# Transformer layers with attention, routed experts and a state-space convolution

A Trainium2 kernel in raw Bass, and a series of changes to it. Each change is traced through the code, then its result is given.

The kernel keeps the activations `x_all`, a normalised copy `nx_all` and its transpose `nxT_all` in SBUF and runs its stages one after another, each inside its own `nc.Block()`. Many stages loop over `G` = 16 groups of `TG` = 4 batch entries, with two-slot buffers chosen by `u` and PSUM banks taken from `ps`. SP issues the loads and stores, Pool stages operands, PE multiplies and transposes, ACT evaluates functions and copies out of PSUM, and DVE does the remaining elementwise work. Order comes from semaphores wrapped in `Signal`, whose `base` counts all steps of earlier stages and whose `upto(n, r)` gives the threshold of step `n` in round `r`. `base` starts at 1, and `prime_signals` raises every semaphore by one step to match.

## The inputs

The reference program's inputs, by name, type and shape:

~~~text
x: float32 [64, 128, 128]
ctx_768: float32 [64, 120, 96]
mask_BxS_bf1: bool [64, 128]
mask_BxS2_bf1: bool [64, 120]
g_xattn: float32 [4]
g_ffn: float32 [4]
L0_xattn_Wq: float32 [128, 128]
L0_xattn_bq: float32 [128]
L0_xattn_Wk: float32 [96, 128]
L0_xattn_bk: float32 [128]
L0_xattn_Wv: float32 [96, 128]
L0_xattn_bv: float32 [128]
L0_xattn_Wo: float32 [128, 128]
L0_xattn_bo: float32 [128]
L0_ffn_rW1: float32 [64, 128]
L0_ffn_rb1: float32 [64]
L0_ffn_ln_g: float32 [64]
L0_ffn_ln_b: float32 [64]
L0_ffn_rW2: float32 [8, 64]
L0_ffn_rb2: float32 [8]
L0_ffn_qW: float32 [8, 128, 128]
L0_ffn_qb: float32 [8, 128]
L0_ffn_kW: float32 [8, 128, 128]
L0_ffn_kb: float32 [8, 128]
L0_ffn_vW: float32 [8, 128, 128]
L0_ffn_vb: float32 [8, 128]
L0_ffn_oW: float32 [8, 128, 128]
L0_ffn_ob: float32 [8, 128]
L1_xattn_Wq: float32 [128, 128]
L1_xattn_Wk: float32 [96, 128]
L1_xattn_Wv: float32 [96, 128]
L1_xattn_W_film_in: float32 [128, 256]
L1_xattn_b_film_in: float32 [256]
L1_xattn_W_film_out: float32 [128, 256]
L1_xattn_b_film_out: float32 [256]
L1_xattn_g_norm_in: float32 [128]
L1_xattn_b_norm_in: float32 [128]
L1_xattn_g_norm_out: float32 [128]
L1_xattn_b_norm_out: float32 [128]
L1_xattn_g_ffn: float32 [128]
L1_xattn_b_ffn: float32 [128]
L1_xattn_W1: float32 [128, 512]
L1_xattn_b1: float32 [512]
L1_xattn_W2: float32 [512, 128]
L1_xattn_b2: float32 [128]
L1_xattn_log_dt: float32 [128]
L1_xattn_A_re: float32 [128, 64]
L1_xattn_A_im: float32 [128, 64]
L1_xattn_C_re: float32 [128, 64]
L1_xattn_C_im: float32 [128, 64]
L1_xattn_D_skip: float32 [128]
L1_xattn_mod_gate: float32 []
L1_ffn_router_w: float32 [128, 8]
L1_ffn_router_b: float32 [8]
L1_ffn_routed_w1: float32 [8, 128, 64]
L1_ffn_routed_w3: float32 [8, 128, 64]
L1_ffn_routed_w2: float32 [8, 64, 128]
L1_ffn_shared_w1: float32 [2, 128, 64]
L1_ffn_shared_w3: float32 [2, 128, 64]
L1_ffn_shared_w2: float32 [2, 64, 128]
L2_xattn_Wq: float32 [128, 1024]
L2_xattn_Wk: float32 [96, 1024]
L2_xattn_Wv: float32 [96, 1024]
L2_xattn_Wo: float32 [1024, 128]
L2_xattn_bo: float32 [128]
L2_ffn_W_router: float32 [128, 8]
L2_ffn_W_gate: float32 [8, 128, 256]
L2_ffn_b_gate: float32 [8, 256]
L2_ffn_W_up: float32 [8, 128, 256]
L2_ffn_b_up: float32 [8, 256]
L2_ffn_W_out: float32 [8, 256, 128]
L2_ffn_b_out: float32 [8, 128]
L3_xattn_w_q: float32 [128, 1024]
L3_xattn_w_kv: float32 [96, 2048]
L3_xattn_w_out: float32 [1024, 128]
L3_xattn_b_out: float32 [128]
L3_ffn_wg: float32 [128, 8]
L3_ffn_w_gate: float32 [8, 128, 512]
L3_ffn_w_down: float32 [8, 512, 128]
~~~

## The kernel

This version passes the check below. Parts that the changes do not touch are left out, as marked.

~~~python
from contextlib import ExitStack
import concourse.bass as bass
from concourse import mybir
ALU = mybir.AluOpType
ACT = mybir.ActivationFunctionType
F32 = mybir.dt.float32
I32 = mybir.dt.int32
U8 = mybir.dt.uint8
X = mybir.AxisListType.X
ds = bass.ds
P = 128
B = 64
NK = 120
CK = 96
TG = 4
G = B // TG
EPS = 1e-5
NEG = -3e38
TAKEN = -3.3e38
MAGIC = 12582912.0
SIGNALS = """
    dma_landed act_step dve_step centred squared squares_summed
    rooted staged turned copied stored routed
    routes_taken x_ready scores_made max_found exp_done probs_turned
    outputs_made sums_inverted outputs_scaled outputs_turned y_made y_added
    gates_copied scores_clipped ones_column_set h1_made h3_made h1_activated
    hidden_in_sbuf chosen shifted counted dma_stored angles_ready
    sines_done kernel_ready setup_step scores_masked probs_averaged c_made
    c_in_sbuf film_made film_read outs_taken_act outs_taken_dve pool_step
    probsT_in_sbuf outputsT_in_sbuf q_made k_made v_made q_in_sbuf k_in_sbuf v_in_sbuf taps_landed_0 taps_landed_1
""".split()
FROM_DMA = ("dma_landed", "dma_stored", "taps_landed_0", "taps_landed_1")
class Signal:
    def __init__(self, sem, step=1):
        self.sem, self.step, self.base, self.per = sem, step, 1, 0
    def stage(self, per, rounds=1):
        self.base += self.per
        self.each, self.per = per, per * rounds
        return self
    def upto(self, n, r=0):
        return (self.base + n) * self.step + r * (self.each * self.step)
class Chain:
    def __init__(self, eng, steps):
        self.eng, self.steps, self.n = eng, steps, 0
    def __call__(self, instruction, r=0):
        self.n += 1
        instruction.then_inc(self.steps.sem, 1)
        self.eng.wait_ge(self.steps.sem, self.steps.upto(self.n, r))
    def end_round(self):
        assert self.n == self.steps.each, (self.n, self.steps.each)
        self.n = 0
class Kernel:
    def __init__(self, nc, dram, ctx):
        self.nc, self.d, self.ctx = nc, dram, ctx
        self.events = {n: Signal(ctx.enter_context(nc.semaphore(n)), 16 if n in FROM_DMA else 1) for n in SIGNALS}
        self.names = {}
        sb = self.sb
        self.x_all = sb("x_all", [P, B, P])
        self.nx_all = sb("nx_all", [P, B, P])
        self.nxT_all = sb("nxT_all", [P, B * P])
        self.ident = sb("ident", [P, P])
        self.ones = sb("ones", [P, P])
        self.cols = sb("cols", [P, 16])
        self.rank = sb("rank", [P, 8])
        self.tg = sb("tg", [P, 8])
        self.ps = ctx.enter_context(nc.psum_tensor("ps", [P, 8, 512], F32))
    def sb(self, name, shape, dt=F32, ctx=None):
        self.names[name] = self.names.get(name, 0) + 1
        name = f"{name}_{self.names[name]}" if self.names[name] > 1 else name
        return (ctx or self.ctx).enter_context(self.nc.sbuf_tensor(name, shape, dt))
    def sig(self, name, per, rounds=1, step=1):
        return self.events[name].stage(per, rounds)
def bc(ap, shape):
    return ap.to_broadcast(shape)
def rounds(eng, outer=1):
    if outer == 1:
        with eng.Fori(0, G // 2) as i:
            for u in range(2):
                yield 0, 2 * i + u, u, 2 * i + u
    else:
        with eng.Fori(0, outer) as e:
            with eng.Fori(0, G // 2) as i:
                for u in range(2):
                    yield e, e * G + 2 * i + u, u, 2 * i + u
def gate_arrays(k, ctx):
    k.logits = k.sb("logits", [P, B, 8], ctx=ctx)
    k.gates = k.sb("gates", [P, 10, B], ctx=ctx)
def prime_signals(k):
    with k.nc.Block() as block:
        @block.sync
        def _(sp):
            for s in k.events.values():
                sp.sem_inc(s.sem, s.step)
def load_inputs(k):
    nc, d = k.nc, k.d
    n = 8
    landed = k.sig("dma_landed", n)
    step = k.sig("act_step", 1)
    made = k.sig("pool_step", 1)
    with nc.Block() as block:
        @block.sync
        def _(sp):
            for q in range(4):
                s = slice(16 * q, 16 * q + 16)
                sp.dma_start(k.x_all[:, s, :], d["x"][s].rearrange("b s c -> s b c")).then_inc(landed.sem, 16)
            sp.dma_start(k.ident[:, :], d["ident"]).then_inc(landed.sem, 16)
            sp.dma_start(k.ones[:, :], d["ones"]).then_inc(landed.sem, 16)
            sp.dma_start(k.cols[:, :], d["cols"]).then_inc(landed.sem, 16)
            sp.dma_start(k.tg[:, :], d["g_rows"].partition_broadcast(P)).then_inc(landed.sem, 16)
        @block.gpsimd
        def _(pool):
            pool.iota(k.rank_i[:, :], [[-1, 8]], base=8, channel_multiplier=0).then_inc(made.sem, 1)
            pool.wait_ge(made.sem, made.upto(1))
            pool.tensor_copy(k.rank[:, :], k.rank_i[:, :])
        @block.scalar
        def _(act):
            act.wait_ge(landed.sem, landed.upto(n))
            act.activation(k.tg[:, :], k.tg[:, :], ACT.Tanh).then_inc(step.sem, 1)
            act.wait_ge(step.sem, step.upto(1))
def layer_norm(k, src, dst, n):
    nc = k.nc
    Q = 4
    BQ = B // Q
    with ExitStack() as ctx:
# ... lines 125 to 132 left out
        with nc.Block() as block:
            @block.vector
            def _(dve):
                link = Chain(dve, chain)
                link(dve.tensor_reduce(total[:, :], src[:, :, :n], X, ALU.add))
                link(dve.tensor_scalar(mean[:, :], total[:, :], 1.0 / n, None, ALU.mult))
                for q in range(Q):
                    s = slice(BQ * q, BQ * (q + 1))
                    dve.tensor_tensor(dst[:, s, :n], src[:, s, :n], bc(mean[:, s].unsqueeze(2), [P, BQ, n]),
                                      ALU.subtract).then_inc(centred.sem, 1)
                for q in range(Q):
                    dve.wait_ge(squared.sem, squared.upto(q + 1))
                    dve.tensor_reduce(total[:, BQ * q:BQ * (q + 1)], sq[:, q % 2], X, ALU.add).then_inc(summed.sem, 1)
                dve.wait_ge(rooted.sem, rooted.upto(1))
                link(dve.reciprocal(rstd[:, :], mean[:, :]))
                for q in range(Q):
                    s = slice(BQ * q, BQ * (q + 1))
                    link(dve.tensor_tensor(dst[:, s, :n], dst[:, s, :n], bc(rstd[:, s].unsqueeze(2), [P, BQ, n]),
                                           ALU.mult))
                link(dve.tensor_copy(total[:, 0:1], rstd[:, 0:1]))
            @block.scalar
            def _(act):
                for q in range(Q):
                    act.wait_ge(centred.sem, centred.upto(q + 1))
                    if q >= 2:
                        act.wait_ge(summed.sem, summed.upto(q - 1))
                    act.activation(sq[:, q % 2], dst[:, BQ * q:BQ * (q + 1), :n], ACT.Square).then_inc(squared.sem, 1)
                act.wait_ge(summed.sem, summed.upto(Q))
                act.activation(mean[:, :], total[:, :], ACT.Sqrt, bias=k.cols[:, 0:1],
                               scale=1.0 / n).then_inc(rooted.sem, 1)
def transpose_rows(k, router=None):
    nc = k.nc
    with ExitStack() as ctx:
        rows = k.sb("tr_rows", [P, 2, TG, P], ctx=ctx)
        cols = k.sb("tr_cols", [P, 2, TG * P], ctx=ctx)
        staged = k.sig("staged", 1, G)
        turned = k.sig("turned", 1, G)
        copied = k.sig("copied", 1, G)
        stored = k.sig("stored", 1, G)
        if router:
            routed = k.sig("routed", 1, G)
            taken = k.sig("routes_taken", 1, G)
            loaded = k.sig("dma_landed", 2)
            w_dram, b_dram, W, target = router
            w = k.sb("tr_w", [P, W], ctx=ctx)
            b = k.sb("tr_b", [P, W], ctx=ctx)
        with nc.Block() as block:
            if router:
                @block.sync
                def _(sp):
                    sp.dma_start(w[:, :], w_dram).then_inc(loaded.sem, 16)
                    sp.dma_start(b[:, :], b_dram.partition_broadcast(P)).then_inc(loaded.sem, 16)
            @block.gpsimd
            def _(pool):
                for _, r, u, g in rounds(pool):
                    if u == 0:
                        pool.wait_ge(turned.sem, turned.upto(0, r))
                    pool.tensor_copy(rows[:, u], k.nx_all[:, ds(g * TG, TG), :]).then_inc(staged.sem, 1)
            @block.tensor
            def _(pe):
                if router:
                    pe.wait_ge(loaded.sem, loaded.upto(2))
                for _, r, u, g in rounds(pe):
                    pe.wait_ge(staged.sem, staged.upto(1, r))
                    if u == 0:
                        pe.wait_ge(copied.sem, copied.upto(0, r))
                    for t in range(TG):
                        mm = pe.transpose(k.ps[:, u, t * P:(t + 1) * P], rows[:, u, t, :], k.ident[:, :])
                    mm.then_inc(turned.sem, 1)
                    if router:
                        pe.wait_ge(copied.sem, copied.upto(1, r))
                        if u == 0:
                            pe.wait_ge(taken.sem, taken.upto(0, r))
                        for t in range(TG):
                            mm = pe.matmul(k.ps[:, 2 + u, t * W:(t + 1) * W], cols[:, u, t * P:(t + 1) * P], w[:, :],
                                           start=True, stop=True)
                        mm.then_inc(routed.sem, 1)
            @block.scalar
            def _(act):
                for _, r, u, g in rounds(act):
                    act.wait_ge(turned.sem, turned.upto(1, r))
                    if u == 0:
                        act.wait_ge(stored.sem, stored.upto(0, r))
                        if router:
                            act.wait_ge(routed.sem, routed.upto(0, r))
                    act.copy(cols[:, u], k.ps[:, u, :]).then_inc(copied.sem, 1)
            @block.vector
            def _(dve):
                if router:
                    dve.wait_ge(loaded.sem, loaded.upto(2))
                for _, r, u, g in rounds(dve):
                    dve.wait_ge(copied.sem, copied.upto(1, r))
                    dve.tensor_copy(k.nxT_all[:, ds(g * (TG * P), TG * P)], cols[:, u]).then_inc(stored.sem, 1)
                    if router:
                        dve.wait_ge(routed.sem, routed.upto(1, r))
                        dve.tensor_tensor(target[:, ds(g * TG, TG), :],
                                          k.ps[:, 2 + u, 0:TG * W].rearrange("p (t w) -> p t w", w=W),
                                          bc(b[:, :].unsqueeze(1), [P, TG, W]), ALU.add).then_inc(taken.sem, 1)
def attention(k, heads, E, nk, scale, weights, gate_col, clip=None, gated=False):
# ... lines 232 to 234 left out
    NS = TG * heads // 4
    per_norm = 4 if narrow else 1
    NN = NS // per_norm
    nh = 16 if narrow else TG
    self_attn = nk == P
    R = E * G
    with ExitStack() as ctx:
# ... lines 242 to 248 left out
        NM = 4 if narrow else 1
        k_sb = k.sb("at_k", [P, NM, TG, nk], ctx=ctx)
        v_sb = k.sb("at_v", [P, TG, heads, dh + 1], ctx=ctx)
        clipped = k.sb("at_clip", [P, 2, 4 * nk], ctx=ctx) if clip else None
        negmax = k.sb("at_max", [P, 2, 4], ctx=ctx)
        probs = k.sb("at_p", [P, 2, 4, nk], ctx=ctx)
        pT = k.sb("at_pT", [P, 2, 4 * P], ctx=ctx)
        rec = k.sb("at_rec", [P, nh], ctx=ctx)
        o_sb = k.sb("at_o", [P, TG, P], ctx=ctx)
        oT = k.sb("at_oT", [P, TG * P], ctx=ctx)
        gcur = k.sb("at_g", [P, TG], ctx=ctx)
        loaded = k.sig("dma_landed", 4, E)
        ready = k.sig("x_ready", 1, R)
        q_ps, k_ps, v_ps = (k.sig(f"{n}_made", 1, R) for n in "qkv")
        q_in, k_in, v_in = (k.sig(f"{n}_in_sbuf", 1, R) for n in "qkv")
        s_ps = k.sig("scores_made", NS, R)
        mx = k.sig("max_found", NS, R)
        ex = k.sig("exp_done", NS, R)
        t_ps = k.sig("probs_turned", NS, R)
        t_in = k.sig("probsT_in_sbuf", NS, R)
        pv = k.sig("outputs_made", NS, R)
# ... lines 270 to 279 left out
        with nc.Block() as block:
            @block.sync
            def _(sp):
                with sp.Fori(0, E) as e:
                    sp.wait_ge(added.sem, added.upto(0, e * G))
                    sp.dma_start(w[:, :, :], weights["w"][ds(e, 1)].rearrange("a p n c -> p (a n) c")
                                 ).then_inc(loaded.sem, 16)
                    sp.dma_start(bcol[:, :], weights["bcol"][ds(e, 1)].rearrange("a p n -> p (a n)")
                                 ).then_inc(loaded.sem, 16)
                    sp.dma_start(vrow[:, :], weights["rows"][ds(e, 1), 0, :].rearrange("a c -> (a c)")
                                 .partition_broadcast(P)).then_inc(loaded.sem, 16)
                    sp.dma_start(orow[:, :], weights["rows"][ds(e, 1), 1, :]).then_inc(loaded.sem, 16)
            @block.gpsimd
            def _(pool):
                for e, r, u, g in rounds(pool, E):
                    if u == 0:
                        pool.wait_ge(v_ps.sem, v_ps.upto(0, r))
                    last = pool.tensor_copy(xT[:, u], k.nxT_all[:, ds(g * (TG * P), TG * P)])
                    if not self_attn:
                        last = pool.tensor_copy(kv[0:CK, u], k.ctxT[:, ds(g * (TG * nk), TG * nk)])
                    last.then_inc(ready.sem, 1)
# ... lines 301 to 379 left out
            def _(act):
                for e, r, u, g in rounds(act, E):
                    for s in range(NS):
                        act.wait_ge(mx.sem, mx.upto(s + 1, r))
                        act.wait_ge(t_ps.sem, t_ps.upto(max(s - 1, 0), r))
                        for j in range(4):
                            src = clipped[:, s % 2, j * nk:(j + 1) * nk] if clip else \
                                k.ps[:, A0 + s % 2, j * nk:(j + 1) * nk]
                            last = act.activation(probs[:, s % 2, j, :], src, ACT.Exp, bias=negmax[:, s % 2, j:j + 1])
                        last.then_inc(ex.sem, 1)
                    act.wait_ge(ot_ps.sem, ot_ps.upto(1, r))
                    act.copy(oT[:, :], k.ps[:, PQ, :]).then_inc(ot_in.sem, 1)
# ... lines 392 to 405 left out
                def fetch(r, s):
                    dve.wait_ge(t_ps.sem, t_ps.upto(s + 1, r))
                    dve.wait_ge(pv.sem, pv.upto(max(s - 1, 0), r))
                    dve.tensor_copy(pT[0:nk, s % 2, :], k.ps[0:nk, T0 + s % 2, :]).then_inc(t_in.sem, 1)
# ... lines 410 to 461 left out
def experts(k, E, MC, func, weights, target, up, pair=False, gate_col=None, gated=True):
    nc = k.nc
    R = E * G
    NY = 2 if pair else 1
    with ExitStack() as ctx:
# ... lines 467 to 474 left out
        ND = 4 + bool(up)
# ... lines 476 to 486 left out
            def _(sp):
                with sp.Fori(0, E) as e:
                    sp.wait_ge(added.sem, added.upto(0, e * G))
                    sp.dma_start(w1[:, :], weights["w1"][ds(e, 1)].rearrange("a p m -> p (a m)")).then_inc(loaded.sem, 16)
                    if up:
                        sp.dma_start(w3[:, :], weights["w3"][ds(e, 1)].rearrange("a p m -> p (a m)")
                                     ).then_inc(loaded.sem, 16)
                    sp.dma_start(w2[:, :, :], weights["w2"][ds(e, 1)].rearrange("a p m c -> p (a m) c")
                                 ).then_inc(loaded.sem, 16)
                    sp.dma_start(bcol[:, :], weights["bcol"][ds(e, 1)].rearrange("a p m -> p (a m)")
                                 ).then_inc(loaded.sem, 16)
                    sp.dma_start(orow[:, :], weights["brow"][ds(e, 1), :]).then_inc(loaded.sem, 16)
# ... lines 499 to 538 left out
            def _(act):
                for e, r, u, g in rounds(act, E):
                    if u == 0:
                        act.wait_ge(loaded.sem, loaded.upto(ND, e))
                    for m in range(MC):
                        n = u * MC + m
                        act.wait_ge(g_ps.sem, g_ps.upto(m + 1, r))
                        if up:
                            act.wait_ge(h_in.sem, h_in.upto(max(m - 1, 0), r))
                            out = act_sb[:, n % 2]
                        else:
                            if m == 0:
                                act.wait_ge(y_ps.sem, y_ps.upto(0, r) if u == 0 else y_ps.upto(0, r - 1))
                            out = hid[:, u, m, :]
                        act.activation(out, k.ps[:, n % 2, :], func, bias=bcol[:, m:m + 1]).then_inc(a_in.sem, 1)
# ... lines 554 to 587 left out
def router_logits(k, h_all, H, rw):
    nc = k.nc
    with ExitStack() as ctx:
# ... lines 591 to 603 left out
        with nc.Block() as block:
            @block.sync
            def _(sp):
                for to, of in ((w2[0:H, :], rw["w2"]), (w2[H:2 * H, :], rw["w2"]), (b2[:, :], rw["b2"].partition_broadcast(P)),
                               (lg[:, :], rw["g"].partition_broadcast(P)), (lb[:, :], rw["b"].partition_broadcast(P))):
                    sp.dma_start(to, of).then_inc(loaded.sem, 16)
            @block.tensor
            def _(pe):
                pe.wait_ge(loaded.sem, loaded.upto(5))
                for _, r, u, g in rounds(pe):
                    pe.wait_ge(staged.sem, staged.upto(1, r))
                    if u == 0:
                        pe.wait_ge(copied.sem, copied.upto(0, r))
                    for t in range(0, TG, 2):
                        mm = pe.transpose(k.ps[:, u, t * H:(t + 2) * H],
                                          rows[:, u, t:t + 2, :].rearrange("p t h -> p (t h)"), k.ident[:, :])
                    mm.then_inc(turned.sem, 1)
                    pe.wait_ge(copied.sem, copied.upto(1, r))
                    if u == 0:
                        pe.wait_ge(taken.sem, taken.upto(0, r))
                    for t in range(TG):
                        a, f = t % 2, slice(H * (t % 2), H * (t % 2) + H)
                        mm = pe.matmul(k.ps[:, 2 + 2 * a + u, (t // 2) * 8:(t // 2 + 1) * 8],
                                       hT[f, u, (t // 2) * P:(t // 2 + 1) * P], w2[f, :], start=True, stop=True)
                    mm.then_inc(routed.sem, 1)
            @block.scalar
            def _(act):
                for _, r, u, g in rounds(act):
                    act.wait_ge(turned.sem, turned.upto(1, r))
                    if u == 0:
                        act.wait_ge(routed.sem, routed.upto(0, r))
                    act.copy(hT[:, u], k.ps[:, u, 0:TG * H]).then_inc(copied.sem, 1)
            @block.vector
            def _(dve):
                link = Chain(dve, chain)
                dve.wait_ge(loaded.sem, loaded.upto(5))
                link(dve.tensor_tensor(h_all[:, :, :], h_all[:, :, :], bc(lg[:, :].unsqueeze(1), [P, B, H]), ALU.mult))
                link(dve.tensor_tensor(h_all[:, :, :], h_all[:, :, :], bc(lb[:, :].unsqueeze(1), [P, B, H]), ALU.add))
                link(dve.tensor_scalar(h_all[:, :, :], h_all[:, :, :], 0.0, None, ALU.max))
                for _, r, u, g in rounds(dve):
                    if u == 0:
                        dve.wait_ge(turned.sem, turned.upto(0, r))
                    dve.tensor_copy(rows[:, u], h_all[:, ds(g * TG, TG), :]).then_inc(staged.sem, 1)
                    dve.wait_ge(routed.sem, routed.upto(1, r))
                    for a in range(2):
                        last = dve.tensor_tensor(k.logits[:, ds(g * TG + a, TG // 2, 2), :],
                                                 k.ps[:, 2 + 2 * a + u, 0:TG * 4].rearrange("p (t w) -> p t w", w=8),
                                                 bc(b2[:, :].unsqueeze(1), [P, TG // 2, 8]), ALU.add)
                    last.then_inc(taken.sem, 1)
def top_two_gates(k, gate_col, plus=None, least=None, shared=0, capacity=None):
    nc = k.nc
    NE = 8
    S3 = [P, B, NE]
    with ExitStack() as ctx:
# ... lines 658 to 674 left out
        with nc.Block() as block:
            if capacity:
                @block.sync
                def _(sp):
                    sp.dma_start(before[:, :], k.d["before"]).then_inc(loaded.sem, 16)
                @block.tensor
                def _(pe):
                    pe.wait_ge(loaded.sem, loaded.upto(1))
                    pe.wait_ge(chosen.sem, chosen.upto(1))
                    for i, one in enumerate((first, second)):
                        flat = one[:, :, :].rearrange("p t e -> p (t e)")
                        pe.matmul(k.ps[:, 2 * i, :], before[:, :], flat, start=True, stop=True)
                        mm = pe.matmul(k.ps[:, 2 * i + 1, :], k.ones[:, :], flat, start=True, stop=True)
                    mm.then_inc(counted.sem, 1)
            @block.scalar
            def _(act):
                act.wait_ge(shifted.sem, shifted.upto(1))
                act.activation(prob[:, :, :], c[:, :, :], ACT.Exp).then_inc(expd.sem, 1)
            @block.vector
            def _(dve):
                link = Chain(dve, chain)
                def wide(col):
                    return bc(col[:, :].unsqueeze(2), S3)
                def pick(values, onehot):
                    link(dve.tensor_reduce(s[:, :], values[:, :, :], X, ALU.max))
                    link(dve.tensor_tensor(b[:, :, :], values[:, :, :], wide(s), ALU.is_equal))
# ... lines 701 to 704 left out
                link(dve.tensor_reduce(m[:, :], lg[:, :, :], X, ALU.max))
                dve.tensor_tensor(c[:, :, :], lg[:, :, :], wide(m), ALU.subtract).then_inc(shifted.sem, 1)
                pick(lg, first)
                link(dve.scalar_tensor_tensor(a[:, :, :], first[:, :, :], -1e30, lg[:, :, :], ALU.mult, ALU.add))
                pick(a, second)
                link(dve.tensor_copy(m[:, 0:1], m[:, 0:1]))
                chosen_now = dve.tensor_tensor(a[:, :, :], first[:, :, :], second[:, :, :], ALU.add)
                chosen_now.then_inc(chosen.sem, 1)
                dve.wait_ge(chosen.sem, chosen.upto(1))
                dve.wait_ge(expd.sem, expd.upto(1))
                link(dve.tensor_reduce(z[:, :], prob[:, :, :], X, ALU.add))
# ... lines 716 to 725 left out
                if capacity:
                    link(dve.memset(zero[:, :], 0.0))
                    dve.wait_ge(counted.sem, counted.upto(1))
                    for i in range(2):
                        link(dve.tensor_copy(tot[:, i].rearrange("p t e -> p (t e)"), k.ps[:, 2 * i + 1, :]))
# ... lines 731 to 748 left out
def ssm_kernel(k, ww, conv_dram):
    nc = k.nc
    N, L = 64, P
    re = k.nx_all[:, :, :]
    im = k.nxT_all[:, :].rearrange("p (n l) -> p n l", l=L)
    with ExitStack() as ctx:
        inp = k.sb("sk_in", [P, 4 * N + 2], ctx=ctx)
        t = [k.sb(f"sk_{i}", [P, N], ctx=ctx) for i in range(12)]
        t1 = k.sb("sk_t1", [P, N, L // 2], ctx=ctx)
        t2 = k.sb("sk_t2", [P, N, L // 2], ctx=ctx)
        row = k.sb("sk_row", [P, 2 * P], ctx=ctx)
        loaded = k.sig("dma_landed", 1)
        stored = k.sig("dma_stored", 1)
        chain = k.sig("dve_step", 400)
        to_sin = k.sig("angles_ready", 2)
        sins = k.sig("sines_done", 2)
        finished = k.sig("kernel_ready", 1)
        with nc.Block() as block:
            @block.sync
            def _(sp):
                sp.dma_start(inp[:, :], ww["ssm"]).then_inc(loaded.sem, 16)
                sp.wait_ge(finished.sem, finished.upto(1))
                sp.dma_start(conv_dram, row[:, :]).then_inc(stored.sem, 16)
                sp.wait_ge(stored.sem, stored.upto(1))
            @block.scalar
            def _(act):
                for i in range(2):
                    act.wait_ge(to_sin.sem, to_sin.upto(i + 1))
                    act.activation(t[2 + i][:, :], t[i][:, :], ACT.Sin).then_inc(sins.sem, 1)
# ... lines 778 to 801 left out
                def col(i, w=N):
                    return t[i][:, 0:w]
# ... lines 804 to 866 left out
                link(dve.tensor_scalar(kk, kk, 2.0, None, ALU.mult))
                link(dve.tensor_scalar(kk[:, 0:1], kk[:, 0:1], skip, None, ALU.add))
                dve.tensor_copy(row[:, 2 * P - 1:2 * P], row[:, 0:1]).then_inc(finished.sem, 1)
                chain.per = chain.each = link.n
def affine(k, target, g_dram, b_dram):
    nc = k.nc
    with ExitStack() as ctx:
        gr = k.sb("af_g", [P, P], ctx=ctx)
        br = k.sb("af_b", [P, P], ctx=ctx)
        loaded = k.sig("dma_landed", 2)
        chain = k.sig("dve_step", 2)
        with nc.Block() as block:
            @block.sync
            def _(sp):
                sp.dma_start(gr[:, :], g_dram.partition_broadcast(P)).then_inc(loaded.sem, 16)
                sp.dma_start(br[:, :], b_dram.partition_broadcast(P)).then_inc(loaded.sem, 16)
            @block.vector
            def _(dve):
                link = Chain(dve, chain)
                dve.wait_ge(loaded.sem, loaded.upto(2))
                for row, op in ((gr, ALU.mult), (br, ALU.add)):
                    link(dve.tensor_tensor(target[:, :, :], target[:, :, :], bc(row[:, :].unsqueeze(1), [P, B, P]), op))
def film_rows(k, block_dve, link, mg, brow, film):
    dve = block_dve
    link(dve.tensor_scalar(film[:, :], brow[:, :], mg, None, ALU.mult))
    link(dve.tensor_scalar(film[:, 0:P], film[:, 0:P], 1.0, None, ALU.add))
def sparse_attention(k, ww, wide):
    nc = k.nc
    H, DH, TOP = 4, 32, 32
    W = H * TG
    with ExitStack() as ctx:
        def sb(name, shape, dt=F32):
            return k.sb("sa_" + name, shape, dt, ctx=ctx)
# ... lines 900 to 916 left out
        m8 = sb("m8", [P, W, 8])
        pad = sb("pad", [P, 1])
        rec = sb("rec", [P, W])
        av = sb("av", [P, TG, NK])
        aT = sb("aT", [P, TG * P])
        cT = sb("cT", [P, TG * P])
        fs = sm[:, :, :].rearrange("p w n -> p (w n)")[:, 0:TG * 2 * P].rearrange("p (t c) -> p t c", t=TG)
        R = G
        NL = 6
        loaded = k.sig("dma_landed", NL)
        setup = k.sig("setup_step", 3)
        ready = k.sig("x_ready", 1, R)
        q_ps, k_ps, v_ps = (k.sig(f"{n}_made", 1, R) for n in "qkv")
        q_in, k_in, v_in = (k.sig(f"{n}_in_sbuf", 1, R) for n in "qkv")
        s_ps = k.sig("scores_made", 1, R)
        s_in = k.sig("scores_masked", 1, R)
        CH = 21
        chain = k.sig("dve_step", CH, R)
        shifted = k.sig("shifted", 1, R)
# ... lines 936 to 943 left out
        with nc.Block() as block:
            @block.sync
            def _(sp):
                for to, of in ((w[:, :, :], ww["sa_w"]), (wf[:, :], ww["film_in"]),
                               (brow[:, :], ww["b_film_in"].partition_broadcast(P)),
                               (mg[:, :], ww["mod_gate"].partition_broadcast(P)),
                               (vm[:, :], k.d["vision_mask"].partition_broadcast(P)),
                               (tm8[:, :], k.d["text_mask"]), ):
                    sp.dma_start(to, of).then_inc(loaded.sem, 16)
            def each(eng):
                with eng.Fori(0, G) as g:
                    yield g
            @block.gpsimd
            def _(pool):
                for g in each(pool):
                    pool.wait_ge(v_ps.sem, v_ps.upto(0, g))
                    pool.tensor_copy(xT[:, :], k.nxT_all[:, ds(g * (TG * P), TG * P)])
                    pool.tensor_copy(kv[0:CK, :], k.ctxT[:, ds(g * (TG * NK), TG * NK)]).then_inc(ready.sem, 1)
            @block.tensor
            def _(pe):
                pe.wait_ge(loaded.sem, loaded.upto(NL))
                for g in each(pe):
                    pe.wait_ge(ready.sem, ready.upto(1, g))
# ... lines 967 to 1002 left out
            def _(act):
                for g in each(act):
                    act.wait_ge(q_ps.sem, q_ps.upto(1, g))
                    act.mul(q_sb[:, :], k.ps[:, 4, :], float(DH) ** -0.5).then_inc(q_in.sem, 1)
                    act.wait_ge(k_ps.sem, k_ps.upto(1, g))
                    act.copy(k_sb[:, :], k.ps[:, 5, 0:TG * NK]).then_inc(k_in.sem, 1)
                    act.wait_ge(v_ps.sem, v_ps.upto(1, g))
                    act.copy(v_sb[0:NK, :, :].rearrange("p t c -> p (t c)"), k.ps[0:NK, 6, :]).then_inc(v_in.sem, 1)
                    act.wait_ge(shifted.sem, shifted.upto(1, g))
                    act.activation(sm[:, :, :], sm[:, :, :], ACT.Exp).then_inc(ex.sem, 1)
                    act.wait_ge(t_ps.sem, t_ps.upto(1, g))
                    act.copy(aT[0:NK, :], k.ps[0:NK, 4, :]).then_inc(t_in.sem, 1)
                    act.wait_ge(c_ps.sem, c_ps.upto(1, g))
                    act.copy(cT[:, :], k.ps[:, 7, :])
                    act.copy(k.nxT_all[:, ds(g * (TG * P), TG * P)], k.ps[:, 7, :]).then_inc(c_in.sem, 1)
            @block.vector
            def _(dve):
                dve.wait_ge(loaded.sem, loaded.upto(NL))
                first = Chain(dve, setup)
                first(dve.tensor_copy(tm[:, :], tm8[:, :]))
                film_rows(k, dve, first, mg[:, :], brow, film)
                link = Chain(dve, chain)
                for g in each(dve):
# ... lines 1026 to 1044 left out
                    dve.tensor_tensor(sm[:, :, :], sm[:, :, :], bc(m0[:, :, 0:1], [P, W, NK]),
                                      ALU.subtract).then_inc(shifted.sem, 1)
                    dve.wait_ge(ex.sem, ex.upto(1, g))
                    link(dve.scalar_tensor_tensor(sm[:, :, :], wk[:, :, :], TAKEN, sm[:, :, :], ALU.is_equal,
# ... lines 1049 to 1066 left out
                    link(dve.tensor_tensor(xw, xw, fs[:, :, 0:P], ALU.mult), g)
                    link(dve.tensor_tensor(xw, xw, fs[:, :, P:2 * P], ALU.add), g)
                    while link.n < CH:
                        link(dve.tensor_copy(rec[:, 0:1], rec[:, 0:1]), g)
                    link.end_round()
def reverse_tokens(k, wide):
    nc = k.nc
    with ExitStack() as ctx:
        rev = k.sb("rv", [P, P], ctx=ctx)
        loaded = k.sig("dma_landed", 1)
        turned = k.sig("turned", 1, G)
        copied = k.sig("copied", 1, G)
        with nc.Block() as block:
            @block.sync
            def _(sp):
                sp.dma_start(rev[:, :], k.d["reversed"]).then_inc(loaded.sem, 16)
            @block.tensor
            def _(pe):
                pe.wait_ge(loaded.sem, loaded.upto(1))
                for _, r, u, g in rounds(pe):
                    if u == 0:
                        pe.wait_ge(copied.sem, copied.upto(0, r))
                    pe.matmul(k.ps[:, u, :], rev[:, :], wide[:, ds(g * TG, TG), :].rearrange("p t c -> p (t c)"),
                              start=True, stop=True).then_inc(turned.sem, 1)
            @block.scalar
            def _(act):
                for _, r, u, g in rounds(act):
                    act.wait_ge(turned.sem, turned.upto(1, r))
                    act.copy(wide[:, ds(g * TG, TG), :].rearrange("p t c -> p (t c)"), k.ps[:, u, :]
                             ).then_inc(copied.sem, 1)
def convolve(k, wide, conv_tensor):
    nc = k.nc
    CC = 16
    NC = P // CC
    with ExitStack() as ctx:
        hk = k.sb("cv_h", [P, 2, CC, P], ctx=ctx)
        loaded = [k.sig(f"taps_landed_{i}", 1, NC // 2) for i in range(2)]
        made = k.sig("turned", 1, NC)
        taken_a = k.sig("outs_taken_act", 1, NC)
        taken_d = k.sig("outs_taken_dve", 1, NC)
        with nc.Block() as block:
            @block.sync
            def _(sp):
                for c in range(NC):
                    if c >= 2:
                        sp.wait_ge(made.sem, made.upto(1, c - 2))
                    src = bass.AP(conv_tensor, c * CC * 2 * P, [[1, P], [2 * P, CC], [1, P]])
                    sp.dma_start(hk[:, c % 2], src).then_inc(loaded[c % 2].sem, 16)
            @block.tensor
            def _(pe):
                for c in range(NC):
                    pe.wait_ge(loaded[c % 2].sem, loaded[c % 2].upto(c // 2 + 1))
                    if c >= 2:
                        pe.wait_ge(taken_a.sem, taken_a.upto(1, c - 2))
                        pe.wait_ge(taken_d.sem, taken_d.upto(1, c - 2))
                    for i in range(CC):
                        mm = pe.matmul(k.ps[:, 2 * (c % 2) + i // 8, (i % 8) * B:(i % 8 + 1) * B], hk[:, c % 2, i, :],
                                       wide[:, :, c * CC + i], start=True, stop=True)
                    mm.then_inc(made.sem, 1)
            @block.scalar
            def _(act):
                for c in range(NC):
                    act.wait_ge(made.sem, made.upto(1, c))
                    act.copy(wide[:, :, c * CC:c * CC + 8].rearrange("p b d -> p d b"),
                             k.ps[:, 2 * (c % 2), :].rearrange("p (d b) -> p d b", b=B)).then_inc(taken_a.sem, 1)
            @block.vector
            def _(dve):
                for c in range(NC):
                    dve.wait_ge(made.sem, made.upto(1, c))
                    dve.tensor_copy(wide[:, :, c * CC + 8:c * CC + 16].rearrange("p b d -> p d b"),
                                    k.ps[:, 2 * (c % 2) + 1, :].rearrange("p (d b) -> p d b", b=B)
                                    ).then_inc(taken_d.sem, 1)
def modulate_out(k, ww, wide):
    nc = k.nc
    with ExitStack() as ctx:
        wf = k.sb("mo_wf", [P, 2 * P], ctx=ctx)
        brow = k.sb("mo_brow", [P, 2 * P], ctx=ctx)
        film = k.sb("mo_film", [P, 2 * P], ctx=ctx)
        mg = k.sb("mo_mg", [P, 1], ctx=ctx)
        cT = k.sb("mo_cT", [P, 2, TG * P], ctx=ctx)
        fs = k.sb("mo_fs", [P, TG, 2 * P], ctx=ctx)
        loaded = k.sig("dma_landed", 3)
        setup = k.sig("setup_step", 2)
        ready = k.sig("x_ready", 1, G)
        f_ps = k.sig("film_made", 1, G)
        f_in = k.sig("film_read", 1, G)
        chain = k.sig("dve_step", 3, G)
        with nc.Block() as block:
            @block.sync
            def _(sp):
                for to, of in ((wf[:, :], ww["film_out"]), (brow[:, :], ww["b_film_out"].partition_broadcast(P)),
                               (mg[:, :], ww["mod_gate"].partition_broadcast(P))):
                    sp.dma_start(to, of).then_inc(loaded.sem, 16)
            @block.gpsimd
            def _(pool):
                for _, r, u, g in rounds(pool):
                    if u == 0:
                        pool.wait_ge(f_ps.sem, f_ps.upto(0, r))
                    pool.tensor_copy(cT[:, u], k.nxT_all[:, ds(g * (TG * P), TG * P)]).then_inc(ready.sem, 1)
            @block.tensor
            def _(pe):
                pe.wait_ge(loaded.sem, loaded.upto(3))
                for _, r, u, g in rounds(pe):
                    pe.wait_ge(ready.sem, ready.upto(1, r))
                    if u == 0:
                        pe.wait_ge(f_in.sem, f_in.upto(0, r))
                    for t in range(TG):
                        mm = pe.matmul(k.ps[:, 2 * u + t // 2, (t % 2) * 2 * P:(t % 2 + 1) * 2 * P],
                                       cT[:, u, t * P:(t + 1) * P], wf[:, :], start=True, stop=True)
                    mm.then_inc(f_ps.sem, 1)
# ... lines 1177 to 1197 left out
    chain = k.sig("dve_step", 1)
    with k.nc.Block() as block:
        @block.vector
        def _(dve):
            link = Chain(dve, chain)
            flat = k.x_all[:, :, :].rearrange("p b c -> p (b c)")
            link(dve.scalar_tensor_tensor(flat, src[:, :, :].rearrange("p b c -> p (b c)"), gate_col, flat,
                                          ALU.mult, ALU.add))
def load_context(k):
    loaded = k.sig("dma_landed", 1)
    with k.nc.Block() as block:
        @block.sync
        def _(sp):
            sp.dma_start(k.ctxT[:, :], k.d["ctxT"]).then_inc(loaded.sem, 16)
            sp.wait_ge(loaded.sem, loaded.upto(1))
def store_output(k, out):
    stored = k.sig("dma_stored", 4)
    with k.nc.Block() as block:
        @block.sync
        def _(sp):
            for q in range(4):
                s = slice(16 * q, 16 * q + 16)
                sp.dma_start(out[s].rearrange("b s c -> s b c"), k.x_all[:, s, :]).then_inc(stored.sem, 16)
            sp.wait_ge(stored.sem, stored.upto(4))
def build(nc, d, out, stages=range(1, 9)):
    conv = nc.dram_tensor("conv_rows", [P, 2 * P], F32, kind="Internal")
    with ExitStack() as ctx:
        k = Kernel(nc, d, ctx)
        k.rank_i = k.sb("rank_i", [P, 8], I32)
        tgc = [k.tg[:, i:i + 1] for i in range(8)]
        def att(name):
            return {"w": d[name + "_w"], "bcol": d[name + "_bcol"], "rows": d[name + "_rows"]}
        def exp_w(name, up):
            r = {"w1": d[name + "_w1"], "w2": d[name + "_w2"], "bcol": d[name + "_bcol"], "brow": d[name + "_brow"]}
            if up:
                r["w3"] = d[name + "_w3"]
            return r
        prime_signals(k)
        load_inputs(k)
        if 3 in stages:
            ssm_kernel(k, d, conv.ap())
        k.ctxT = k.sb("ctxT", [CK, B * NK])
        load_context(k)
        if 1 in stages:
            layer_norm(k, k.x_all, k.nx_all, P)
            transpose_rows(k)
            attention(k, 16, 1, NK, 8 ** -0.5, att("a0"), tgc[0], clip=10000.0)
# ... lines 1245 to 1303 left out
def layouts(i):
# ... lines 1305 to 1324 left out
    def attn(name, wq, wk, wv, wo, bq=None, bk=None, bv=None, bo=None):
        E = wq.shape[0]
# ... lines 1327 to 1338 left out
    L = "L0_xattn_"
    attn("a0", *(a[L + n][None] for n in ("Wq", "Wk", "Wv", "Wo", "bq", "bk", "bv", "bo")))
    L = "L0_ffn_"
    attn("m0", *(np.transpose(a[L + n], (0, 2, 1)) for n in ("qW", "kW", "vW", "oW")),
         *(a[L + n] for n in ("qb", "kb", "vb", "ob")))
    def cut(w):
        return np.transpose(w.reshape(w.shape[0], 8, P), (1, 0, 2))
# ... lines 1346 to 1350 left out
    L = "L0_ffn_"
    d["m0_rw1"], d["m0_rb1"] = a[L + "rW1"].T, a[L + "rb1"]
    d["m0_r_w2"], d["m0_r_b2"], d["m0_r_g"], d["m0_r_b"] = a[L + "rW2"].T, a[L + "rb2"], a[L + "ln_g"], a[L + "ln_b"]
    L = "L1_xattn_"
# ... lines 1355 to 1366 left out
    def moe(name, w1, w2, w3=None, b1=None, b3=None, b2=None):
        E, _, M = w1.shape
        MC = M // P
# ... lines 1370 to 1380 left out
    L = "L1_ffn_"
    w1, w3, w2 = (np.concatenate([a[L + "routed_" + n], a[L + "shared_" + n]]) for n in ("w1", "w3", "w2"))
    def two(w):
        return np.transpose(w.reshape(5, 2, P, 64), (0, 2, 1, 3)).reshape(5, P, P)
    moe("m1", two(w1), w2.reshape(5, P, P), two(w3))
    d["m1_rw"], d["m1_rb"] = a[L + "router_w"], a[L + "router_b"]
    L = "L2_ffn_"
    moe("m2", a[L + "W_gate"], a[L + "W_out"], a[L + "W_up"], a[L + "b_gate"], a[L + "b_up"], a[L + "b_out"])
    d["m2_rw"] = a[L + "W_router"]
    L = "L3_ffn_"
# ... lines 1391 to 1393 left out
STAGES = range(1, 9)
def kernel(**inputs):
# ... lines 1396 to 1399 left out
    for name, v in layouts(inputs).items():
        arrays["in_" + name] = v
        dram[name] = nc.dram_tensor("in_" + name, v.shape, mybir.dt.from_np(v.dtype), kind="ExternalInput").ap()
    out = nc.dram_tensor("out_0", (B, P, P), F32, kind="ExternalOutput").ap()
# ... lines 1404 to 1406 left out
~~~

## The check

Each version is built for the chip and then run in the instruction-level simulator with its race detector on. The run must end, and the outputs must be finite and agree with the reference within bounds. A version can fail by a data race (a PSUM bank conflict among them), a semaphore race, a deadlock, NaN or inf, wrong values, a read of memory that it has not written, or a refusal by the build. The simulator fills memory that was never written with NaN and refuses most reads of bytes that still belong to an earlier tile.

## Change 1, to the kernel above

~~~diff
--- before.py
+++ after.py
@@ -1211,7 +1211,7 @@
             sp.dma_start(k.ctxT[:, :], k.d["ctxT"]).then_inc(loaded.sem, 16)
             sp.wait_ge(loaded.sem, loaded.upto(1))
 def store_output(k, out):
-    stored = k.sig("dma_stored", 4)
+    stored = k.sig("dma_stored", 4, step=16)
     with k.nc.Block() as block:
         @block.sync
         def _(sp):
@@ -1223,6 +1223,7 @@
     conv = nc.dram_tensor("conv_rows", [P, 2 * P], F32, kind="Internal")
     with ExitStack() as ctx:
         k = Kernel(nc, d, ctx)
+        k.sig("pool_step", 1)
         k.rank_i = k.sb("rank_i", [P, 8], I32)
         tgc = [k.tg[:, i:i + 1] for i in range(8)]
         def att(name):
@@ -1232,7 +1233,6 @@
             if up:
                 r["w3"] = d[name + "_w3"]
             return r
-        prime_signals(k)
         load_inputs(k)
         if 3 in stages:
             ssm_kernel(k, d, conv.ap())
~~~

The change drops the `prime_signals(k)` call from `build`, adds a `k.sig("pool_step", 1)` call there, and passes `step=16` in `store_output`. Two things are to be checked: whether every semaphore still receives the one step that `Signal`'s starting `base` of 1 counts, and whether `made.upto(1)` in `load_inputs` equals the increments `pool_step` gets after both stagings.

`Signal.__init__` sets `base` to 1, and the step this counts came from `sp.sem_inc(s.sem, s.step)` in `prime_signals`. With the call gone, no printed line that still runs adds it. In `load_inputs`, eight DMAs of 16 bring `dma_landed` to 128, while `landed.upto(n)` is (1 + 8) * 16 = 144. ACT therefore stays before its `Tanh`. The `step=16` in `store_output` changes nothing, because `sig` never reads `step`.

`pool_step` is now staged twice. The first call leaves `base` at 1 and `per` at 1; the second, in `load_inputs`, makes `base` 2. `made.upto(1)` is then (2 + 1) * 1 = 3.

The `iota` is the only printed instruction still run that raises `pool_step`, by 1, and it stands before the wait in Pool's own stream. Pool needs two more raises that have no source, so it never starts `tensor_copy`. ACT's missing 16 could only come from SP's DMAs in later blocks, and this block does not close while Pool and ACT are held. The circle is shut: a deadlock.

Verdict: it deadlocks.

Result: the version deadlocked.

~~~text
DeadlockException: Deadlock detected!
simulate(): machine quiescent with 7 timeline(s) still parked — deadlock:
  The program has branches, so an instruction said to be still to come may never run.
  Core 0: PL is stuck at I-64 (TensorCopy, kernel.py:114): pool_step (Sem147) is 1 and must be >= 3. Everything found on this core that adds to it has run; PL I-62 (Iota, kernel.py:112) is the last in program order.
  Core 0: DVE is stuck at I-78 (EventSemaphore, just before kernel.py:784): barrier_Pool_Activation_PE_DVE_SP_release (Sem97) is 0 and must be >= 1. PL I-83 (EventSemaphore) would add 4, but comes 4 instructions after I-64, where PL is stuck; 45 more instructions would add to it.
[cut]
~~~

## Change 2, to the kernel above

This one passes the check and is taken as given; a later change starts from it.

~~~diff
--- before.py
+++ after.py
@@ -40,14 +40,14 @@
     def upto(self, n, r=0):
         return (self.base + n) * self.step + r * (self.each * self.step)
 class Chain:
-    def __init__(self, eng, steps):
-        self.eng, self.steps, self.n = eng, steps, 0
+    def __init__(self, eng, signal):
+        self.eng, self.signal, self.n = eng, signal, 0
     def __call__(self, instruction, r=0):
         self.n += 1
-        instruction.then_inc(self.steps.sem, 1)
-        self.eng.wait_ge(self.steps.sem, self.steps.upto(self.n, r))
+        instruction.then_inc(self.signal.sem, 1)
+        self.eng.wait_ge(self.signal.sem, self.signal.upto(self.n, r))
     def end_round(self):
-        assert self.n == self.steps.each, (self.n, self.steps.each)
+        assert self.n == self.signal.each, (self.n, self.signal.each)
         self.n = 0
 class Kernel:
     def __init__(self, nc, dram, ctx):
~~~

## Change 3, on top of change 2

This one passes the check and is taken as given; later changes start from it.

~~~diff
--- before.py
+++ after.py
@@ -52,7 +52,7 @@
 class Kernel:
     def __init__(self, nc, dram, ctx):
         self.nc, self.d, self.ctx = nc, dram, ctx
-        self.events = {n: Signal(ctx.enter_context(nc.semaphore(n)), 16 if n in FROM_DMA else 1) for n in SIGNALS}
+        self.signals = {n: Signal(ctx.enter_context(nc.semaphore(n)), 16 if n in FROM_DMA else 1) for n in SIGNALS}
         self.names = {}
         sb = self.sb
         self.x_all = sb("x_all", [P, B, P])
@@ -69,7 +69,7 @@
         name = f"{name}_{self.names[name]}" if self.names[name] > 1 else name
         return (ctx or self.ctx).enter_context(self.nc.sbuf_tensor(name, shape, dt))
     def sig(self, name, per, rounds=1, step=1):
-        return self.events[name].stage(per, rounds)
+        return self.signals[name].stage(per, rounds)
 def bc(ap, shape):
     return ap.to_broadcast(shape)
 def rounds(eng, outer=1):
@@ -89,7 +89,7 @@
     with k.nc.Block() as block:
         @block.sync
         def _(sp):
-            for s in k.events.values():
+            for s in k.signals.values():
                 sp.sem_inc(s.sem, s.step)
 def load_inputs(k):
     nc, d = k.nc, k.d
@@ -1073,7 +1073,7 @@
     nc = k.nc
     with ExitStack() as ctx:
         rev = k.sb("rv", [P, P], ctx=ctx)
-        loaded = k.sig("dma_landed", 1)
+        loaded = k.sig("dma_landed", 1, step=16)
         turned = k.sig("turned", 1, G)
         copied = k.sig("copied", 1, G)
         with nc.Block() as block:
@@ -1100,7 +1100,7 @@
     NC = P // CC
     with ExitStack() as ctx:
         hk = k.sb("cv_h", [P, 2, CC, P], ctx=ctx)
-        loaded = [k.sig(f"taps_landed_{i}", 1, NC // 2) for i in range(2)]
+        loaded = [k.sig(f"taps_landed_{i}", 1, NC // 2, step=16) for i in range(2)]
         made = k.sig("turned", 1, NC)
         taken_a = k.sig("outs_taken_act", 1, NC)
         taken_d = k.sig("outs_taken_dve", 1, NC)
~~~

## Change 4, on top of change 3

~~~diff
--- before.py
+++ after.py
@@ -94,9 +94,8 @@
 def load_inputs(k):
     nc, d = k.nc, k.d
     n = 8
-    landed = k.sig("dma_landed", n)
+    landed = k.sig("dma_landed", n, step=16)
     step = k.sig("act_step", 1)
-    made = k.sig("pool_step", 1)
     with nc.Block() as block:
         @block.sync
         def _(sp):
@@ -109,8 +108,8 @@
             sp.dma_start(k.tg[:, :], d["g_rows"].partition_broadcast(P)).then_inc(landed.sem, 16)
         @block.gpsimd
         def _(pool):
-            pool.iota(k.rank_i[:, :], [[-1, 8]], base=8, channel_multiplier=0).then_inc(made.sem, 1)
-            pool.wait_ge(made.sem, made.upto(1))
+            pool.iota(k.rank_i[:, :], [[-1, 8]], base=8, channel_multiplier=0).then_inc(k.signals["pool_step"].sem, 1)
+            pool.wait_ge(k.signals["pool_step"].sem, 1)
             pool.tensor_copy(k.rank[:, :], k.rank_i[:, :])
         @block.scalar
         def _(act):
@@ -172,7 +171,7 @@
         if router:
             routed = k.sig("routed", 1, G)
             taken = k.sig("routes_taken", 1, G)
-            loaded = k.sig("dma_landed", 2)
+            loaded = k.sig("dma_landed", 2, step=16)
             w_dram, b_dram, W, target = router
             w = k.sb("tr_w", [P, W], ctx=ctx)
             b = k.sb("tr_b", [P, W], ctx=ctx)
@@ -1073,7 +1072,7 @@
     nc = k.nc
     with ExitStack() as ctx:
         rev = k.sb("rv", [P, P], ctx=ctx)
-        loaded = k.sig("dma_landed", 1, step=16)
+        loaded = k.sig("dma_landed", 1)
         turned = k.sig("turned", 1, G)
         copied = k.sig("copied", 1, G)
         with nc.Block() as block:
@@ -1100,7 +1099,7 @@
     NC = P // CC
     with ExitStack() as ctx:
         hk = k.sb("cv_h", [P, 2, CC, P], ctx=ctx)
-        loaded = [k.sig(f"taps_landed_{i}", 1, NC // 2, step=16) for i in range(2)]
+        loaded = [k.sig(f"taps_landed_{i}", 1, NC // 2) for i in range(2)]
         made = k.sig("turned", 1, NC)
         taken_a = k.sig("outs_taken_act", 1, NC)
         taken_d = k.sig("outs_taken_dve", 1, NC)
~~~

The change makes `load_inputs` raise and await `pool_step` directly at the value 1 instead of through a staged `made`, and moves some `step=16` arguments between `k.sig` calls. Two things are to be checked: whether only the `iota`'s completion can bring `pool_step` to 1 before `tensor_copy` reads `rank_i`, and whether the `dma_landed` and `taps_landed` thresholds still count 16 per DMA.

`prime_signals` still runs before `load_inputs` in `build`, and its loop over `k.signals.values()` includes `pool_step`, which it raises by `s.step` = 1. The `iota` raises it by 1 again. The new wait is `pool.wait_ge(k.signals["pool_step"].sem, 1)`. Two raises can reach that value, and the priming one alone does. In the version it starts from, `made.upto(1)` was 2 and needed both.

So the wait is already satisfied when Pool reaches it, and `tensor_copy` reads `rank_i` with no semaphore ordering it after the `iota` that writes it. The Trainium skill's page GPSIMD Engine Reference says consecutive Pool instructions are no barrier between the cores. The stale read it describes is of partitions a different core wrote; here each core copies partitions it filled itself, so it is the race detector's rule that is broken.

The DMA thresholds hold: `sig` ignores `step`, `FROM_DMA` gives 16, and `landed.upto(n)` is 144 = 16 + 8 * 16. The unordered read of `rank_i` is a data race.

Verdict: it fails with a data race.

Result: the version failed with a data race.

~~~text
RaceCondition: Single-core race (core 0)
READ(rank_i) without proper synchronization with prior op WRITE(rank_i) which is Pool instruction #6, but this READ is only synchronized with Pool instructions through #4.
Prior Instruction I-135 :  PL Iota out=[dt.int32@rank_i_set:[[8, 128], [1, 8]]] pattern=[[-1, 8]] base=8 channel_multiplier=0  update:S[pool_step]++1
Current Instruction I-137 :  PL TensorCopy wait:S[pool_step]>=1 out=[dt.float32@rank_set:[[8, 128], [1, 8]]] in=[dt.int32@rank_i_set:[[8, 128], [1, 8]]] 
~~~

## Change 5, on top of change 3

~~~diff
--- before.py
+++ after.py
@@ -18,21 +18,9 @@
 NEG = -3e38
 TAKEN = -3.3e38
 MAGIC = 12582912.0
-SIGNALS = """
-    dma_landed act_step dve_step centred squared squares_summed
-    rooted staged turned copied stored routed
-    routes_taken x_ready scores_made max_found exp_done probs_turned
-    outputs_made sums_inverted outputs_scaled outputs_turned y_made y_added
-    gates_copied scores_clipped ones_column_set h1_made h3_made h1_activated
-    hidden_in_sbuf chosen shifted counted dma_stored angles_ready
-    sines_done kernel_ready setup_step scores_masked probs_averaged c_made
-    c_in_sbuf film_made film_read outs_taken_act outs_taken_dve pool_step
-    probsT_in_sbuf outputsT_in_sbuf q_made k_made v_made q_in_sbuf k_in_sbuf v_in_sbuf taps_landed_0 taps_landed_1
-""".split()
-FROM_DMA = ("dma_landed", "dma_stored", "taps_landed_0", "taps_landed_1")
 class Signal:
     def __init__(self, sem, step=1):
-        self.sem, self.step, self.base, self.per = sem, step, 1, 0
+        self.sem, self.step, self.base, self.per = sem, step, 0, 0
     def stage(self, per, rounds=1):
         self.base += self.per
         self.each, self.per = per, per * rounds
@@ -52,7 +40,7 @@
 class Kernel:
     def __init__(self, nc, dram, ctx):
         self.nc, self.d, self.ctx = nc, dram, ctx
-        self.signals = {n: Signal(ctx.enter_context(nc.semaphore(n)), 16 if n in FROM_DMA else 1) for n in SIGNALS}
+        self.signals = {}
         self.names = {}
         sb = self.sb
         self.x_all = sb("x_all", [P, B, P])
@@ -69,7 +57,10 @@
         name = f"{name}_{self.names[name]}" if self.names[name] > 1 else name
         return (ctx or self.ctx).enter_context(self.nc.sbuf_tensor(name, shape, dt))
     def sig(self, name, per, rounds=1, step=1):
-        return self.signals[name].stage(per, rounds)
+        if name not in self.signals:
+            self.signals[name] = Signal(self.ctx.enter_context(self.nc.semaphore(name)), step)
+        s = self.signals[name]
+        return s.stage(per, rounds)
 def bc(ap, shape):
     return ap.to_broadcast(shape)
 def rounds(eng, outer=1):
@@ -85,18 +76,11 @@
 def gate_arrays(k, ctx):
     k.logits = k.sb("logits", [P, B, 8], ctx=ctx)
     k.gates = k.sb("gates", [P, 10, B], ctx=ctx)
-def prime_signals(k):
-    with k.nc.Block() as block:
-        @block.sync
-        def _(sp):
-            for s in k.signals.values():
-                sp.sem_inc(s.sem, s.step)
 def load_inputs(k):
     nc, d = k.nc, k.d
     n = 8
-    landed = k.sig("dma_landed", n)
+    landed = k.sig("dma_landed", n, step=16)
     step = k.sig("act_step", 1)
-    made = k.sig("pool_step", 1)
     with nc.Block() as block:
         @block.sync
         def _(sp):
@@ -109,8 +93,8 @@
             sp.dma_start(k.tg[:, :], d["g_rows"].partition_broadcast(P)).then_inc(landed.sem, 16)
         @block.gpsimd
         def _(pool):
-            pool.iota(k.rank_i[:, :], [[-1, 8]], base=8, channel_multiplier=0).then_inc(made.sem, 1)
-            pool.wait_ge(made.sem, made.upto(1))
+            pool.iota(k.rank_i[:, :], [[-1, 8]], base=8, channel_multiplier=0).then_inc(k.signals["pool_step"].sem, 1)
+            pool.wait_ge(k.signals["pool_step"].sem, 1)
             pool.tensor_copy(k.rank[:, :], k.rank_i[:, :])
         @block.scalar
         def _(act):
@@ -172,7 +156,7 @@
         if router:
             routed = k.sig("routed", 1, G)
             taken = k.sig("routes_taken", 1, G)
-            loaded = k.sig("dma_landed", 2)
+            loaded = k.sig("dma_landed", 2, step=16)
             w_dram, b_dram, W, target = router
             w = k.sb("tr_w", [P, W], ctx=ctx)
             b = k.sb("tr_b", [P, W], ctx=ctx)
@@ -257,7 +241,7 @@
         o_sb = k.sb("at_o", [P, TG, P], ctx=ctx)
         oT = k.sb("at_oT", [P, TG * P], ctx=ctx)
         gcur = k.sb("at_g", [P, TG], ctx=ctx)
-        loaded = k.sig("dma_landed", 4, E)
+        loaded = k.sig("dma_landed", 4, E, step=16)
         ready = k.sig("x_ready", 1, R)
         q_ps, k_ps, v_ps = (k.sig(f"{n}_made", 1, R) for n in "qkv")
         q_in, k_in, v_in = (k.sig(f"{n}_in_sbuf", 1, R) for n in "qkv")
@@ -757,8 +741,8 @@
         t1 = k.sb("sk_t1", [P, N, L // 2], ctx=ctx)
         t2 = k.sb("sk_t2", [P, N, L // 2], ctx=ctx)
         row = k.sb("sk_row", [P, 2 * P], ctx=ctx)
-        loaded = k.sig("dma_landed", 1)
-        stored = k.sig("dma_stored", 1)
+        loaded = k.sig("dma_landed", 1, step=16)
+        stored = k.sig("dma_stored", 1, step=16)
         chain = k.sig("dve_step", 400)
         to_sin = k.sig("angles_ready", 2)
         sins = k.sig("sines_done", 2)
@@ -873,7 +857,7 @@
     with ExitStack() as ctx:
         gr = k.sb("af_g", [P, P], ctx=ctx)
         br = k.sb("af_b", [P, P], ctx=ctx)
-        loaded = k.sig("dma_landed", 2)
+        loaded = k.sig("dma_landed", 2, step=16)
         chain = k.sig("dve_step", 2)
         with nc.Block() as block:
             @block.sync
@@ -923,7 +907,7 @@
         fs = sm[:, :, :].rearrange("p w n -> p (w n)")[:, 0:TG * 2 * P].rearrange("p (t c) -> p t c", t=TG)
         R = G
         NL = 6
-        loaded = k.sig("dma_landed", NL)
+        loaded = k.sig("dma_landed", NL, step=16)
         setup = k.sig("setup_step", 3)
         ready = k.sig("x_ready", 1, R)
         q_ps, k_ps, v_ps = (k.sig(f"{n}_made", 1, R) for n in "qkv")
@@ -1145,7 +1129,7 @@
         mg = k.sb("mo_mg", [P, 1], ctx=ctx)
         cT = k.sb("mo_cT", [P, 2, TG * P], ctx=ctx)
         fs = k.sb("mo_fs", [P, TG, 2 * P], ctx=ctx)
-        loaded = k.sig("dma_landed", 3)
+        loaded = k.sig("dma_landed", 3, step=16)
         setup = k.sig("setup_step", 2)
         ready = k.sig("x_ready", 1, G)
         f_ps = k.sig("film_made", 1, G)
@@ -1204,14 +1188,14 @@
             link(dve.scalar_tensor_tensor(flat, src[:, :, :].rearrange("p b c -> p (b c)"), gate_col, flat,
                                           ALU.mult, ALU.add))
 def load_context(k):
-    loaded = k.sig("dma_landed", 1)
+    loaded = k.sig("dma_landed", 1, step=16)
     with k.nc.Block() as block:
         @block.sync
         def _(sp):
             sp.dma_start(k.ctxT[:, :], k.d["ctxT"]).then_inc(loaded.sem, 16)
             sp.wait_ge(loaded.sem, loaded.upto(1))
 def store_output(k, out):
-    stored = k.sig("dma_stored", 4)
+    stored = k.sig("dma_stored", 4, step=16)
     with k.nc.Block() as block:
         @block.sync
         def _(sp):
@@ -1223,6 +1207,7 @@
     conv = nc.dram_tensor("conv_rows", [P, 2 * P], F32, kind="Internal")
     with ExitStack() as ctx:
         k = Kernel(nc, d, ctx)
+        k.sig("pool_step", 1)
         k.rank_i = k.sb("rank_i", [P, 8], I32)
         tgc = [k.tg[:, i:i + 1] for i in range(8)]
         def att(name):
@@ -1232,7 +1217,6 @@
             if up:
                 r["w3"] = d[name + "_w3"]
             return r
-        prime_signals(k)
         load_inputs(k)
         if 3 in stages:
             ssm_kernel(k, d, conv.ap())
~~~

The change creates each semaphore at its first `k.sig` call with the step given there, starts `base` at 0, removes `prime_signals`, and waits for `pool_step` at 1. Two things are to be checked: whether the first `k.sig` call for each DMA-raised semaphore passes `step=16`, and whether all thresholds, `pool_step`'s included, match semaphores that start at zero.

`build` runs `load_inputs` before every stage, and there `k.sig("dma_landed", n, step=16)` creates that semaphore. Later calls find the name in `self.signals`, so the step they pass is not used. `dma_stored` is first named in `ssm_kernel`, or in `store_output` if stage 3 is absent, both with `step=16`. `taps_landed_0` and `taps_landed_1` are created in `convolve`, whose calls in the version it starts from already carry `step=16`. Every DMA-raised semaphore gets 16.

`base` drops from 1 to 0 and the priming step goes with it, so thresholds and totals fall together. `landed.upto(n)` is 8 * 16 = 128, the eight loads. With `ssm_kernel` run, `load_context` starts at `base` 9 and waits for 160, which is 128 + 16 + 16. Slot waits such as `turned.upto(0, r)` are 0 in the first round at `base` 0, when the slots are unused.

`pool_step` is created in `build` before `load_inputs` reads it from the dictionary. It starts at zero and the `iota` alone raises it, so the wait for 1 orders `tensor_copy` after the `iota`.

Verdict: it passes the check.

Result: the version passed the check.
